# A change to a kernel

A Trainium2 kernel in Tile. Each change is traced through the code before it is run; then its result is given, and at the end why.

## The inputs

From the reference program:

~~~python
kernel_name = 'mk_conv_preact_d2_conv_nhwc128_61e03d'
~~~

The reference program's inputs, by name, type and shape:

~~~text
x: float32 [32, 56, 56, 128]
L0_conv_rpb_table: float32 [169, 4]
L0_conv_w_qkv: float32 [384, 128]
L0_conv_w_proj: float32 [128, 128]
L0_conv_b_proj: float32 [128]
L1_conv_w0: float32 [128, 128, 32]
L1_conv_w1: float32 [128, 128, 32]
L1_conv_W1: float32 [128, 512]
L1_conv_b1: float32 [512]
L1_conv_W2: float32 [512, 128]
L1_conv_b2: float32 [128]
~~~

## The kernel

This version passes the check below. Parts that the changes do not touch are left out, as marked.

~~~python
from contextlib import ExitStack
import numpy as np
import concourse.bass as bass
import concourse.tile as tile
from concourse import mybir
from concourse.masks import make_identity
from concourse._compat import with_exitstack
F32 = mybir.dt.float32
AF = mybir.ActivationFunctionType
ALU = mybir.AluOpType
AX = mybir.AxisListType
P = 128
S = 56
C = 128
WS = 7
SS = 3
SE = S + SS
NH = 4
HD = C // NH
WT = WS * WS
NWR = S // WS
RT = WS * S
NT = S * S
NM = 32
FF = 512
NF = FF // P
TC = 2 * S
NCH = NT // TC
NG = NT // (8 * S)
GT = 8 * S
NL = 4 * S
JP = 64
HB = 512
HALVES = (slice(0, P // 2), slice(P // 2, P))
SQRT_S = float(np.sqrt(float(S)))
QS = HD ** (-0.5)
FF_GROUPS = (HB, HB, HB, HB, HB, 320, 256)
FF_AT = (8, 9, 10, 12, 13, 14, 15)
KB = 32
CONV_BEGIN = NWR + 3
# ... lines 41 to 61 left out
):
    nc = tc.nc
    NB = x.shape[0]
    const = ctx.enter_context(tc.tile_pool(name="const", bufs=1))
    big = ctx.enter_context(tc.tile_pool(name="big", bufs=1))
    work = ctx.enter_context(tc.tile_pool(name="work", bufs=2))
    small = ctx.enter_context(tc.tile_pool(name="small", bufs=2))
    psum = ctx.enter_context(tc.tile_pool(name="psum", bufs=2, space=bass.MemoryType.PSUM))
    dram = ctx.enter_context(tc.tile_pool(name="dram", bufs=2, space=bass.MemoryType.DRAM))
    def bank(tag, bufs):
        return psum.tile([P, HB], F32, tag=tag, name=tag, bufs=bufs)
    def attn_bank():
        return bank("pa", 4)
    def conv_bank():
        return bank("pc", 4)
    def chunks_of(t, b, n0, n1):
        tok = t[b].rearrange("h w c -> (h w) c")
        wrap = (S - SS) // 2
        if n0 < wrap:
            e = min(n1, wrap)
            part = tok[SS * S + n0 * TC : SS * S + e * TC].rearrange("(n p) c -> p n c", p=TC)
            yield n0, e, slice(0, TC), part
        if n0 <= wrap < n1:
            yield wrap, wrap + 1, slice(0, S), t[b, S - 1].unsqueeze(1)
            yield wrap, wrap + 1, slice(S, TC), t[b, 0].unsqueeze(1)
        if n1 > wrap + 1:
            a = max(n0, wrap + 1)
            t0 = (2 * a + SS) % S * S
            part = tok[t0 : t0 + (n1 - a) * TC].rearrange("(n p) c -> p n c", p=TC)
            yield a, n1, slice(0, TC), part
    def halved(dst, lhsT, rhs, start=True, stop=True):
        for p in range(0, dst.shape[0], P // 2):
            ps = slice(p, min(p + P // 2, dst.shape[0]))
            nc.tensor.matmul(dst[ps], lhsT=lhsT[:, ps], rhs=rhs, start=start, stop=stop)
    def load_part(t, b, k):
        h = NCH // 2
        for a, e, p, src in chunks_of(x, b, k * h, (k + 1) * h):
            nc.sync.dma_start(t[p, a:e], src)
    def load_image(b, parts=2):
        t = big.tile([TC, NCH, C], F32, tag="xl", name="xl", bufs=2)
        for k in range(parts):
            load_part(t, b, k)
        return t
    xls = {0: load_image(0)}
    FIRST = ("gavg", "wqkv", "bproj")
    def const_load(shape, src, name):
        t = const.tile(shape, F32, tag=name, name=name)
        (nc.scalar if name in FIRST else nc.sync).dma_start(t, src)
        return t
    ident = const.tile([P, P], F32, tag="ident", name="ident")
    make_identity(nc, ident)
    ident_x = const.tile([TC, 2, SE], F32, tag="ident_x", name="ident_x")
    for r in range(2):
        nc.vector.tensor_copy(ident_x[:, r, :S], ident[:TC, r * S : (r + 1) * S])
        nc.vector.tensor_copy(ident_x[:, r, S:], ident[:TC, r * S : r * S + SS])
    gavg = const_load([P, P], group_avg, "gavg")
    wqkv = const_load([P, 3 * C], w_qkv_t, "wqkv")
    wproj = const_load([P, C], w_proj_t, "wproj")
    bproj = const_load([TC, C], b_proj.partition_broadcast(TC), "bproj")
    rpb = work.tile([P, 4, C], F32, tag="zT", name="rpb").rearrange("p n c -> p (n c)")
    rpb = rpb[:, : NH * WT].rearrange("p (h y x) -> p h y x", h=NH, y=WS)
    nc.vector.memset(rpb, 0.0)
    span = 2 * WS - 1
    with nc.allow_non_contiguous_dma(reason="relative position bias, once"):
        cols = work.tile([P, 4, C], F32, tag="zT", name="rpb_cols").rearrange("p n c -> p (n c)")
        cols = cols[:WS, : NH * span * WS].rearrange("p (h y x) -> p h y x", h=NH, y=span)
        for ix in range(WS):
            src = bass.AP(
                rpb_rev.tensor, rpb_rev.offset + WS - 1 - ix, [[span, NH * span], [1, WS]]
            )
            (nc.scalar if ix % 2 else nc.sync).dma_start(
# ... lines 133 to 139 left out
    mask_sb = work.tile([P, 4, C], F32, tag="res", name="mask").rearrange("p n c -> p (n c)")
# ... lines 141 to 143 left out
        rows = slice(hh * JP, hh * JP + WT)
        for k, src in enumerate((shift_mask[:, 0, 0:WT], shift_mask[:, 2, JP : JP + WT])):
            nc.sync.dma_start(mask_sb[rows, :, k], src.rearrange("r p j -> p r j"))
    NP = NWR // 2
    bm = const.tile([P, 2, 2, NP, 2, WT], F32, tag="bm", name="bm")
    nc.gpsimd.memset(bm, 0.0)
    rpb_f = rpb.rearrange("p (t u) y x -> p t u (y x)", u=2)
    def bias_and_mask(engine, r, t, half):
        rows = slice(half * JP, half * JP + WT)
        for k, p0, p1 in ((0, 0, NP - half), (1, NP - half, NP)):
            for p in range(p0, p1):
                engine.tensor_tensor(
                    bm[rows, r, t, p],
                    rpb_f[rows, t],
                    mask_sb[rows, r, k].unsqueeze(1).to_broadcast([WT, 2, WT]),
                    ALU.add,
                )
    for t in range(2):
        for half in range(2):
            bias_and_mask(nc.vector, 0, t, half)
    dct_w = const_load([TC, 2 * NM], dct, "dct_w")
    dct_h = const.tile([TC, 2 * NM], F32, tag="dct_h", name="dct_h")
# ... lines 166 to 168 left out
    idctw = const.tile([P, 2 * S], F32, tag="idctw", name="idctw")
    idcth = const.tile([P, S, 2], F32, tag="idcth", name="idcth")
    def back_weights(li):
        if li == 0:
            nc.gpsimd.memset(idctw, 0.0)
            nc.gpsimd.memset(idcth, 0.0)
        with nc.allow_non_contiguous_dma(reason="constant, once"):
            for blk in range(4 * li, 4 * li + 4):
                ls = slice(blk * NM // 2, (blk + 1) * NM // 2)
                modes = slice(blk // 2 * NM + blk % 2, (blk // 2 + 1) * NM, 2)
                nc.sync.dma_start(idctw[ls], idct_w[modes, li * 2 * S : (li + 1) * 2 * S])
                src = idct_h.rearrange("p (h r) -> p h r", r=4)[modes, :, 2 * li : 2 * li + 2]
                nc.sync.dma_start(idcth[ls, : S - SS], src[:, SS:])
                nc.sync.dma_start(idcth[ls, S - SS :], src[:, :SS])
    w1sb = const.tile([P, NM, C], F32, tag="w1sb", name="w1sb")
    w0sb = const.tile([P, NM, C], F32, tag="w0sb", name="w0sb")
    def mix_weights(k):
        dst, src = ((w1sb, w1), (w0sb, w0))[k // 4]
        m = slice(k % 4 * NM // 4, (k % 4 + 1) * NM // 4)
        nc.gpsimd.memset(dst[:, m.start, :1], 0.0)
        nc.sync.dma_start(dst[:, m], src[:, m])
    wff1 = const.tile([P, FF], F32, tag="wff1", name="wff1")
    b1sb = const.tile([P, NF], F32, tag="b1sb", name="b1sb")
    wff2 = const.tile([P, NF, C], F32, tag="wff2", name="wff2")
    b2sb = const.tile([P, C], F32, tag="b2sb", name="b2sb")
    def ff_weights():
        nc.sync.dma_start(wff1, W1)
        nc.sync.dma_start(b1sb, b1.rearrange("(f p) -> p f", p=P))
        nc.sync.dma_start(wff2, W2.rearrange("(f p) o -> p f o", p=P))
        nc.sync.dma_start(b2sb, b2.partition_broadcast(P))
    mhalf = const.tile([P, 1], F32, tag="mhalf", name="mhalf")
    nc.gpsimd.memset(mhalf, -0.5)
    gmean = const.tile([TC, P], F32, tag="gmean", name="gmean")
    nc.gpsimd.memset(gmean, 1.0 / (4 * NT))
    k_sb = big.tile([P, 2, NWR, WT], F32, tag="k", name="k")
    heads = const.tile([P, 2], F32, tag="heads", name="heads")
    nc.vector.memset(heads, 0.0)
    for h in range(NH):
        nc.vector.memset(heads[h * HD : (h + 1) * HD, h % 2 : h % 2 + 1], 1.0)
    q_sb = big.tile([P, RT + JP - WT], F32, tag="q", name="q")
    nc.gpsimd.memset(q_sb, 0.0)
    v_sb = [big.tile([P, NP, C], F32, tag=f"v{i}", name=f"v{i}") for i in range(3)]
    a_sb = [big.tile([P, NH, NP, WT], F32, tag=f"a{i}", name=f"a{i}") for i in range(2)]
    own_sb = big.tile([P, 2, NH * NP, KB], F32, tag="own_blocks", name="own_blocks")
    off_sb = big.tile([P, 2, NH * NP, KB], F32, tag="off_blocks", name="off_blocks")
    nc.gpsimd.memset(own_sb, 0.0)
    nc.gpsimd.memset(off_sb, 0.0)
    class Image:
        pass
    def image_begin(b):
        im = Image()
        im.b = b
        im.half = b not in xls
        im.x = load_image(b, 1) if im.half else xls.pop(b)
        im.xw, im.eT = {}, {}
        im.st = small.tile([P, NWR, 6], F32, tag="st0", name="st0", bufs=2)
        im.part = small.tile([TC, 2, C // 4, NWR], F32, tag="part", name="part", bufs=1)
        im.scr = dram.tile([S, S, C], F32, tag="scr", name="scr", bufs=2)
        return im
    def image_groups(im, i):
        pt = [conv_bank() if i % 4 else attn_bank() for _ in range(2)]
        pts = [
            p[:, : n * S].rearrange("p (j r s) -> p j r s", r=n, s=WS) for p, n in zip(pt, (8, 6))
        ]
        for c in range(7):
            nc.tensor.transpose(
                pts[c // 4][:, :, 2 * (c % 4) : 2 * (c % 4) + 2],
                im.x[:, WS * i // 2 + c],
                ident_x[:, :, SS:].rearrange("p r (j s) -> p j r s", s=WS),
            )
        for k in range(2):
            im.xw[i + k] = big.tile([P, RT + JP - WT], F32, tag="xw", name="xw", bufs=10)
            nc.gpsimd.memset(im.xw[i + k][:, RT:], 0.0)
            xw = im.xw[i + k][:, :RT]
            dst = xw.rearrange("p (j r s) -> p j r s", r=WS, s=WS)
            if k:
                nc.scalar.copy(dst[:, :, 0], pts[0][:, :, WS])
                nc.scalar.copy(
                    dst[:, :, 1:].rearrange("p j r s -> p j (r s)"),
                    pts[1].rearrange("p j r s -> p j (r s)"),
                )
            else:
                nc.scalar.copy(
                    dst.rearrange("p j r s -> p j (r s)"),
                    pts[0][:, :, :WS].rearrange("p j r s -> p j (r s)"),
                )
            nc.vector.bn_stats(im.st[:, i + k], xw)
        if im.b > 1:
            image_bias(im, i)
    def image_bias(im, i):
        n0, n1 = WS * i // 2, WS * (i + 2) // 2
        for a, e in ((n0, n0 + 4), (n0 + 4, n1)):
            piece = im.x[:, a:e]
            nc.gpsimd.tensor_tensor(
                piece, piece, bproj.unsqueeze(1).to_broadcast([TC, e - a, C]), ALU.add
            )
    stat = const.tile([P, C // 4], F32, tag="stat", name="stat")
    nc.vector.memset(stat, 0.0)
    def image_norm(im):
        GR = C // 16
        def average(out, src):
            sums = small.tile([P, GR], F32, tag="gsums", name="gsums", bufs=2)
            nc.vector.tensor_reduce(
                sums, src.rearrange("p (g c) -> p g c", c=4), axis=AX.X, op=ALU.add
            )
            nc.vector.tensor_scalar(
                out.rearrange("p (g c) -> p g c", c=4),
                sums.unsqueeze(2).to_broadcast([P, GR, 4]),
                0.25,
                None,
                ALU.mult,
            )
        yield
        nc.vector.bn_aggr(stat[:, 0:2], im.st)
        turned = small.tile([P, 32], F32, tag="turned", name="turned", bufs=2)
        nc.vector.transpose(turned, stat)
        mean = small.tile([P, 2, 32], F32, tag="gmeans", name="gmeans", bufs=2)
        average(mean[:, 0], turned)
        nc.vector.tensor_tensor(turned, turned, mean[:, 0], ALU.subtract)
        nc.vector.tensor_tensor(turned, turned, turned, ALU.mult)
        average(mean[:, 1], turned)
        back = small.tile([P, 2, 32], F32, tag="back", name="back", bufs=2)
        nc.vector.transpose(
            back.rearrange("p k c -> p (k c)"), mean.rearrange("p k c -> p (k c)")
        )
        gm = back[:, 0, 0:1]
        nc.vector.tensor_scalar(im.xw[0][:, RT : RT + 1], gm, -1.0, None, ALU.mult)
        ve = small.tile([P, 1], F32, tag="ve", name="ve")
        nc.vector.scalar_tensor_tensor(
            out=ve, in0=back[:, 0, 1:2], scalar=1e-5, in1=back[:, 1, 0:1], op0=ALU.add, op1=ALU.add
        )
        rstd = small.tile([P, 1], F32, tag="rstd0", name="rstd0")
        nc.gpsimd.tensor_tensor(rstd, ve, mhalf, ALU.pow)
        im.w = work.tile([P, 3 * C], F32, tag="wn", name="wn")
        im.bias = small.tile([P, 5], F32, tag="bqkv", name="bqkv")
        yield
        nb = small.tile([P, 1], F32, tag="nb0", name="nb0")
        nc.vector.scalar_tensor_tensor(
            out=nb, in0=gm, scalar=-1.0, in1=rstd, op0=ALU.mult, op1=ALU.mult
        )
        nc.scalar.mul(im.w, wqkv, rstd)
        yield
        pb = attn_bank()
        halved(pb[:, 0:1], wqkv[:, 2 * C :], nb)
        nc.vector.tensor_copy(im.bias[:, 2:3], pb[:, 0:1])
        yield
    def attn_qk(im, i, first):
        n = RT if i else RT + 1
        q, src = q_sb, im.xw[i][:, :n]
        pq = attn_bank()
        halved(pq[:, :n], im.w[:, 0:C], src)
        if i == 0:
            nc.scalar.mul(im.bias[:, 0:1], pq[:, RT:n], QS)
        nc.scalar.activation(
            q[:, :RT], pq[:, :RT], AF.Identity, bias=im.bias[:, 0:1], scale=QS
        )
        pk = attn_bank()
        halved(pk[:, :n], im.w[:, C : 2 * C], src)
        if i == 0:
            for u in range(2):
                nc.scalar.mul(im.bias[:, 3 + u : 4 + u], pk[:, RT:n], heads[:, u : u + 1])
        pk3 = pk[:, :RT].rearrange("p (w j) -> p w j", j=WT)
        nc.scalar.activation(
            k_sb[:, 0], pk3, AF.Identity, bias=im.bias[:, 3:4], scale=heads[:, 0:1]
        )
        if first:
            nc.scalar.activation(
                k_sb[:, 1], pk3, AF.Identity, bias=im.bias[:, 4:5], scale=heads[:, 1:2]
            )
        else:
            nc.vector.tensor_scalar(
                k_sb[:, 1], pk3, heads[:, 1:2], im.bias[:, 4:5], ALU.mult, ALU.add
            )
    def attn_v(im, i, r):
        pv = attn_bank()
        for w in range(NWR):
            hs = HALVES[w % 2]
            j = w // 2
            nc.tensor.matmul(
                pv[hs, j * C : (j + 1) * C],
                lhsT=im.xw[i][:, w * WT : w * WT + JP],
                rhs=im.w[:, 2 * C : 3 * C],
                start=True,
                stop=True,
            )
        nc.scalar.copy(v_sb[r % 3].rearrange("j p c -> j (p c)"), pv)
    def attn_scores(im, i, r):
        q, a = q_sb, a_sb[r % 2]
        ps = [attn_bank(), attn_bank()]
        for pr in range(NP):
            for hp in range(2):
                cs = HALVES[hp]
                for e in range(2):
                    w = 2 * pr + e
                    nc.tensor.matmul(
                        ps[hp][HALVES[e], pr * 2 * WT : (pr + 1) * 2 * WT],
                        lhsT=q[cs, w * WT : w * WT + JP],
# ... lines 366 to 376 left out
    def attn_max(r):
        a3 = a_sb[r % 2].rearrange("p t w j -> p (t w) j")
        mx = small.tile([P, 2 * NWR], F32, tag="mx", name="mx")
        nc.vector.tensor_reduce(mx, a3, axis=AX.X, op=ALU.max)
        nc.gpsimd.tensor_tensor(
            a3, a3, mx.unsqueeze(2).to_broadcast([P, 2 * NWR, WT]), ALU.subtract
        )
    def attn_exp(r):
        a2 = a_sb[r % 2].rearrange("p t w j -> p (t w j)")
        nc.scalar.activation(a2, a2, AF.Exp)
    def attn_divide(r, turn):
        a3 = a_sb[r % 2].rearrange("p t w j -> p (t w) j")
        sm = small.tile([P, 2 * NWR], F32, tag="sm", name="sm")
        nc.vector.tensor_reduce(sm, a3, axis=AX.X, op=ALU.add)
        rs = small.tile([P, 2 * NWR], F32, tag="rs", name="rs")
        nc.vector.reciprocal(rs, sm)
        turn()
        for dst in (off_sb, own_sb):
            for k, (j0, n) in enumerate(((0, KB), (KB, WT - KB))):
                nc.gpsimd.tensor_tensor(
                    dst[:, k, :, :n],
                    a3[:, :, j0 : j0 + n],
                    rs.unsqueeze(2).to_broadcast([P, 2 * NWR, n]),
                    ALU.mult,
                )
        for p in range(0, P, JP):
            lo, hi = slice(p, p + KB), slice(p + KB, p + JP)
            nc.sync.dma_start(own_sb[lo, 1], off_sb[hi, 0])
            nc.sync.dma_start(own_sb[hi, 0], off_sb[lo, 1])
    def attn_transpose(im, i):
        eT = work.tile([P, NH * NP, JP], F32, tag="eT", name="eT")
        nc.vector.transpose(eT.rearrange("p t (k j) -> p k t j", k=2), own_sb)
        im.eT[i] = eT
    def attn_values(im, i, r):
        v = v_sb[r % 3]
        po = [attn_bank(), attn_bank()]
        HALF = RT // 2
        po4 = [p[:, :HALF].rearrange("p (r n s) -> p n r s", r=WS, s=WS) for p in po]
        eT = im.eT.pop(i)
        for pr in range(NP):
            for h in range(NH):
                for u in range(2):
                    ks = slice(u * JP, u * JP + WT)
                    nc.tensor.matmul(
                        po4[u][h * HD : (h + 1) * HD, pr],
                        lhsT=v[ks, pr, h * HD : (h + 1) * HD],
                        rhs=eT[ks, h * NP + pr, :WT],
                        start=True,
                        stop=True,
                    )
        if i % 2 == 0:
            im.oT = work.tile([P, 2 * RT], F32, tag="oT", name="oT")
        oT = im.oT
        oTr = oT[:, i % 2 * RT : (i % 2 + 1) * RT].rearrange("p (r x) -> p r x", x=S)
        for u in range(2):
            src = po[u][:, :HALF].rearrange("p (r f x) -> p r f x", r=WS, f=NP)
            n = NP - u
            dst = bass.AP(
                oTr.tensor,
                oTr[:, :, SS + u * WS :].offset,
                [oTr.ap[0], [S, WS], [2 * WS, n], [1, WS]],
            )
            parts = [(dst, src[:, :, :n])]
            if u:
                parts += [
                    (oTr[:, :, S - WS + SS :], src[:, :, n, : WS - SS]),
                    (oTr[:, :, 0:SS], src[:, :, n, WS - SS :]),
                ]
            for d, f in parts:
                if u:
                    nc.vector.tensor_scalar(d, f, im.bias[:, 2:3], None, ALU.add)
                else:
                    nc.scalar.activation(d, f, AF.Identity, bias=im.bias[:, 2:3])
    def attn_project(im, i):
        oT = im.oT
        n0, n1 = WS * i // 2, WS * (i + 1) // 2
        base = i // 2 * WS
        pp = attn_bank()
        for n in range(n0, n1):
            halved(
                pp[:TC, (n - n0) * C : (n - n0 + 1) * C],
                oT[:, (n - base) * TC : (n - base + 1) * TC],
                wproj,
            )
        piece = im.x[:, n0:n1]
        nc.vector.tensor_tensor(
            piece,
            pp[:TC, : (n1 - n0) * C].rearrange("p (n c) -> p n c", c=C),
            piece,
            ALU.add,
        )
        nc.sync.dma_start(
            im.scr[2 * n0 : 2 * n1].rearrange("(n r) w c -> (r w) n c", r=2), piece
        )
    def attn_sums(im, i):
        n0, n1 = WS * i // 2, WS * (i + 1) // 2
        piece = im.x[:, n0:n1]
        nc.vector.tensor_reduce(
            im.part[:, 0, :, i],
            piece.rearrange("p n (g c) -> p g n c", c=4),
            axis=AX.XY,
            op=ALU.add,
        )
        yield
        sq = work.tile([P, 4, C], F32, tag="z", name="sq", bufs=3)[:TC, : n1 - n0]
        nc.scalar.activation(sq, piece, AF.Square)
        nc.vector.tensor_reduce(
            im.part[:, 1, :, i],
            sq.rearrange("p n (g c) -> p g n c", c=4),
            axis=AX.XY,
            op=ALU.add,
        )
        yield
    def fourier_stats(im):
        tot = small.tile([TC, 2, C // 4], F32, tag="tot", name="tot")
        nc.vector.tensor_reduce(
            tot.rearrange("p k g -> p (k g)"),
            im.part.rearrange("p k g i -> p (k g) i")[:, :, : NWR - 1],
            axis=AX.X,
            op=ALU.add,
        )
        yield
        pg = attn_bank()
        rows = (tot, im.part[:, :, :, NWR - 1])
        for k, t in enumerate(rows):
            t = t.rearrange("p k g -> p (k g)")
            halved(pg[:, : C // 2], gmean, t, start=(k == 0), stop=(k == 1))
        own = small.tile([P, 2, C // 4], F32, tag="own", name="own", bufs=1)
        nc.vector.scalar_tensor_tensor(
            out=own,
            in0=pg[:, : C // 2].rearrange("p (k g) -> p k g", k=2),
            scalar=4.0,
            in1=gavg.rearrange("p (g c) -> p g c", c=4)[:, :, 0]
            .unsqueeze(1)
            .to_broadcast([P, 2, C // 4]),
            op0=ALU.mult,
            op1=ALU.mult,
        )
        ms = small.tile([P, 2], F32, tag="ms", name="ms")
        nc.vector.tensor_reduce(ms, own, axis=AX.X, op=ALU.add)
        nm2 = small.tile([P, 1], F32, tag="nm2", name="nm2")
        nc.vector.scalar_tensor_tensor(
            out=nm2, in0=ms[:, 0:1], scalar=-1.0, in1=ms[:, 0:1], op0=ALU.mult, op1=ALU.mult
        )
        ve = small.tile([P, 1], F32, tag="ve1", name="ve1")
        nc.vector.scalar_tensor_tensor(
            out=ve, in0=nm2, scalar=1e-5, in1=ms[:, 1:2], op0=ALU.add, op1=ALU.add
        )
        rstd = small.tile([P, 1], F32, tag="rstd1", name="rstd1")
        nc.gpsimd.tensor_tensor(rstd, ve, mhalf, ALU.pow)
        shift = small.tile([P, 1], F32, tag="shift", name="shift")
        nc.vector.scalar_tensor_tensor(
            out=shift, in0=ms[:, 0:1], scalar=-SQRT_S, in1=rstd, op0=ALU.mult, op1=ALU.mult
        )
        im.rstd, im.shift = rstd, shift
        im.zT, im.zscr = {}, {}
        yield
    CH = 7
    def transform(im, width, g):
        if g == 0:
            y = big.tile([P, NM * S + JP - S], F32, tag="y", name="y", bufs=2)
            nc.gpsimd.memset(y[:, NM * S :], 0.0)
            if width:
                im.yw = y
            else:
                im.yh = y
        y = im.yw if width else im.yh
        if width:
            tok = im.x[:, CH * g : CH * (g + 1)]
        else:
            tok = im.cols.pop(g)
        dct_sb = dct_w if width else dct_h
        py = conv_bank()
        for c in range(CH):
            for hs in HALVES:
                nc.tensor.matmul(
                    py[hs, c * 2 * NM : (c + 1) * 2 * NM],
                    lhsT=tok[:, c, hs],
                    rhs=dct_sb,
                    start=True,
                    stop=True,
                )
        y = y[:, : NM * S].rearrange("p (k s) -> p k s", s=S)
        nc.scalar.mul(
            y[:, :, 2 * CH * g : 2 * CH * (g + 1)].rearrange("p k (n r) -> p k n r", r=2),
            py[:, : 2 * CH * NM].rearrange("p (n k r) -> p k n r", k=NM, r=2),
            im.rstd,
        )
        if g == NCH // CH - 1:
            nc.scalar.activation(y[:, 0], y[:, 0], AF.Identity, bias=im.shift)
    def load_columns(im, g):
        t = work.tile([TC, CH, C], F32, tag="htok", name="htok", bufs=2)
        src = im.scr.rearrange("h (n r) c -> r h n c", r=2)
        for r in range(2):
            nc.sync.dma_start(t[r * S : (r + 1) * S], src[r, :, CH * g : CH * (g + 1)])
        im.cols[g] = t
    def mix(im, width, g):
        y, wmix = (im.yw, w0sb) if width else (im.yh, w1sb)
        if g == 0:
            im.zscr[width] = dram.tile([S, 2, NM // 2, C], F32, tag="zscr", name="zscr", bufs=3)
# ... lines 577 to 587 left out
        z = work.tile([P, 4, C], F32, tag="z", name="z", bufs=3)
# ... lines 589 to 593 left out
    LINES = [(l, min(16, S - l)) for l in range(0, S, 16)]
    def load_modes(im, width, g):
        l0, n = LINES[g]
        zT = work.tile([P, 4, C], F32, tag="zT", name="zT", bufs=2)
        nc.sync.dma_start(
            zT[:, : n // 4],
            im.zscr[width][l0 : l0 + n].rearrange("(m r) u k c -> (r u k) m c", r=4),
        )
        im.zT[width, g] = zT
    def modes_back(im, width, g):
        if not width and g == 0:
            im.xf = big.tile([P, S, S], F32, tag="xf", name="xf", bufs=2)
# ... lines 606 to 630 left out
    def ff_in(im, g):
        t0, n = sum(FF_GROUPS[:g]), FF_GROUPS[g]
        k, last = n // P, n % P
        xff = im.xf.rearrange("p r w -> p (r w)")
        scr_tok = im.scr.rearrange("h w c -> (h w) c")
        res = work.tile([P, 4, C], F32, tag="res", name="res")
        nc.sync.dma_start(
            res[:, :k], scr_tok[t0 : t0 + k * P].rearrange("(n p) c -> p n c", p=P)
        )
        if last:
            nc.sync.dma_start(res[:last, k], scr_tok[t0 + k * P : t0 + n])
        for c0, c1, m in ((0, k, P), (k, k + 1, last)):
            if m:
                nc.gpsimd.tensor_tensor(
                    res[:m, c0:c1],
                    res[:m, c0:c1],
                    b2sb[:m].unsqueeze(1).to_broadcast([m, c1 - c0, C]),
                    ALU.add,
                )
        im.res = res
        im.hid = []
        for f in range(NF):
            ph = conv_bank()
            halved(ph[:, :n], wff1[:, f * P : (f + 1) * P], xff[:, t0 : t0 + n])
            hf = work.tile([P, HB], F32, tag="hid", name="hid", bufs=NF)
            nc.scalar.activation(hf[:, :n], ph[:, :n], AF.Relu, bias=b1sb[:, f : f + 1])
            im.hid.append(hf)
    def ff_out(im, g):
        t0, n = sum(FF_GROUPS[:g]), FF_GROUPS[g]
        k, last = n // P, n % P
# ... lines 661 to 673 left out
        parts = [(0, k, P), (k, k + 1, last)]
# ... lines 675 to 701 left out
    images = {}
    def row(r):
        return (images[r // NWR], r % NWR) if 0 <= r < NB * NWR else (None, 0)
    def fourier(cycle):
        b, c = divmod(cycle - CONV_BEGIN, NWR)
        return [(images[b - k], c + k * NWR) for k in (1, 0) if 0 <= b - k < NB]
    def back_groups(c):
        if c in (5, 6, 7, 8):
            return [(c >= 7, (c + 1) % 2 * 2 + j) for j in range(2)]
        return []
    def load_back(cycle):
        for im, c in fourier(cycle):
            for width, g in back_groups(c):
                load_modes(im, width, g)
    def nothing():
        while True:
            yield
    def start_stats(im):
        im.stats = fourier_stats(im)
        im.cols = {}
        next(im.stats)
    def load_first(cycle):
        for im, c in fourier(cycle):
            if c == 0:
                load_columns(im, 0)
                load_columns(im, 1)
    def divide_and_turn(cycle):
        def turn():
            im, i = row(cycle - 2)
            if im:
                attn_transpose(im, i)
        if row(cycle - 1)[0]:
            attn_divide(cycle - 1, turn)
        else:
            turn()
    def halves_first(cycle, norm):
        begins = [im for im, c in fourier(cycle) if c == 0]
        for im in begins:
            if cycle > CONV_BEGIN:
                start_stats(im)
        last, j = row(cycle - 4)
        sums = attn_sums(last, j) if last and cycle > CONV_BEGIN else nothing()
        if not begins:
            divide_and_turn(cycle)
        next(sums)
        im, i = row(cycle)
        if begins:
            next(sums)
            divide_and_turn(cycle)
        if im:
            attn_qk(im, i, False)
        if has_ff(cycle):
            next(norm, None)
        if not begins:
            next(sums)
        for im, c in fourier(cycle):
            if c in FF_AT:
                ff_in(im, FF_AT.index(c))
    def has_ff(cycle):
        return any(c in FF_AT for _, c in fourier(cycle))
    def half_columns(cycle, rest=False):
        for im, c in fourier(cycle):
            if rest and c != 3:
                continue
            if c == 0:
                next(im.stats)
                for g in range(4):
                    transform(im, True, g)
            elif c in (1, 2):
                for g in (2 * c - 2, 2 * c - 1):
                    transform(im, False, g)
                    if c == 1:
                        load_columns(im, g + 2)
            elif c == 3:
                for g in range(2):
                    mix(im, False, g + 2 * rest)
            elif c in (4, 5):
                for g in (2 * c - 8, 2 * c - 7):
                    mix(im, True, g)
    def quarters(cycle):
        def back():
            for im, c in fourier(cycle):
                for width, g in back_groups(c):
                    modes_back(im, width, g)
        if not has_ff(cycle):
            back()
        im, i = row(cycle)
        if im:
            attn_scores(im, i, cycle)
        if has_ff(cycle):
            back()
    def eighths(cycle):
        im, i = row(cycle - 3)
        if im:
            attn_values(im, i, cycle - 3)
    def next_groups(cycle):
        b, i = divmod(cycle, NWR)
        if b + 1 < NB:
            for j in ({4: (0, 2), 5: (4, 6)} if b == 0 else {6: (0, 2, 4, 6)}).get(i, ()):
                image_groups(images[b + 1], j)
    def last_out(cycle):
        for im, c in fourier(cycle):
            if c in FF_AT:
                ff_out(im, FF_AT.index(c))
    def halves_last(cycle, norm):
        im, i = row(cycle)
        if im:
            attn_v(im, i, cycle)
        if has_ff(cycle):
            half_columns(cycle)
        half_columns(cycle, True)
        load_back(cycle + 1)
        next_begin(cycle)
        load_first(cycle)
        next(norm, None)
        if row(cycle)[0]:
            attn_exp(cycle)
        im, j = row(cycle - 3)
        if im:
            last_out(cycle)
            attn_project(im, j)
    def next_begin(cycle):
        b, i = divmod(cycle, NWR)
        if b + 1 < NB and i == 3:
            images[b + 1] = image_begin(b + 1)
        if b + 1 < NB and i == 4 and images[b + 1].half:
            load_part(images[b + 1].x, b + 1, 1)
    def first_rows(cycle, norm):
        im, i = row(cycle)
        if im:
            attn_qk(im, i, True)
        if cycle:
            attn_exp(cycle - 1)
        im3, i3 = row(cycle - 3)
        if im3:
            attn_values(im3, i3, cycle - 3)
        divide_and_turn(cycle)
        if im:
            attn_scores(im, i, cycle)
            attn_max(cycle)
        if im3:
            attn_project(im3, i3)
        next(norm, None)
        last, j = row(cycle - 4)
        if last:
            for _ in attn_sums(last, j):
                pass
        if im:
            attn_v(im, i, cycle)
        if cycle < NWR // 2:
            image_bias(im, 2 * cycle)
        elif cycle >= NWR - 2 and cycle < NWR + 2:
            image_bias(images[1], 2 * (cycle - NWR + 2))
        if cycle in (4, 5):
            for half in range(2):
                bias_and_mask(nc.gpsimd, 1, cycle - 4, half)
        next_begin(cycle)
        next_groups(cycle)
        if cycle == 0 and NB > 1:
            xls[1] = load_image(1)
        if 1 < cycle < 10:
            mix_weights(cycle - 2)
        if cycle in (6, 7):
            back_weights(cycle - 6)
        if cycle == 8:
            ff_weights()
        if cycle == CONV_BEGIN - 1:
            start_stats(im3)
            for _ in attn_sums(im3, i3):
                pass
            attn_exp(cycle)
    ET = mybir.EngineType
    with tc.manual_schedule(engines={ET.PE, ET.Activation, ET.DVE, ET.Pool}):
        images[0] = image_begin(0)
        for i in range(0, NWR, 2):
            image_groups(images[0], i)
        norm = image_norm(images[0])
        for _ in range(3):
            next(norm)
        for cycle in range(NB * NWR + CONV_BEGIN + FF_AT[-1] - NWR + 1):
            if cycle < CONV_BEGIN:
                first_rows(cycle, norm)
            else:
                halves_first(cycle, norm)
                if not row(cycle - 3)[0]:
                    half_columns(cycle)
                    half_columns(cycle, True)
                    load_first(cycle)
                    last_out(cycle)
                    quarters(cycle)
                    load_back(cycle + 1)
                    continue
                if not has_ff(cycle):
                    half_columns(cycle)
                eighths(cycle)
                quarters(cycle)
                if not has_ff(cycle):
                    next(norm, None)
                if row(cycle)[0]:
                    attn_max(cycle)
                next_groups(cycle)
                halves_last(cycle, norm)
            b, i = divmod(cycle, NWR)
            if i == (NWR - 2 if b else NWR - 3) and b + 1 < NB:
                norm = image_norm(images[b + 1])
                next(norm, None)
def _constants():
    inner, edge = np.zeros(WS, np.int64), (np.arange(WS) >= WS - SS).astype(np.int64)
    mask = np.zeros((2, 3, P, WT), np.float32)
    for r, rows in enumerate((inner, edge)):
        for s in range(3):
            for half in range(2):
                cols = edge if (s == 2 and half == 1) else inner
                region = (2 * rows[:, None] + cols[None, :]).reshape(-1)
                m = np.where(region[:, None] != region[None, :], -100.0, 0.0)
                mask[r, s, half * JP : half * JP + WT] = m
    gavg = np.kron(np.eye(C // 4), np.full((4, 4), 0.25)).astype(np.float32)
    n = np.arange(S)
    d = np.cos(np.pi * (n[None, :] + 0.5) * np.arange(NM)[:, None] / S) * np.sqrt(2.0 / S)
    d[0] = np.sqrt(1.0 / S)
    two, four = np.eye(2), np.eye(4)
    dct = np.einsum("rq,kw->rwkq", two, d).reshape(TC, 2 * NM)
    idct_w = np.einsum("rq,kw->rkqw", four, d).reshape(4 * NM, NL)
    idct_h = np.einsum("rq,kh->rkhq", four, d).reshape(4 * NM, NL)
    out = {"shift_mask": mask, "group_avg": gavg, "dct": dct}
    out |= {"idct_w": idct_w, "idct_h": idct_h}
    return {k: np.ascontiguousarray(v, dtype=np.float32) for k, v in out.items()}
def kernel(**inputs):
# ... lines 930 to 948 left out
    for name, a in given.items():
        a = np.ascontiguousarray(a)
        arrays[f"in_{name}_dram"] = a
        args.append(
            nc.dram_tensor(
# ... lines 954 to 956 left out
    args.append(nc.dram_tensor("out_0_dram", x.shape, F32, kind="ExternalOutput").ap())
# ... lines 958 to 962 left out
~~~

## The check

Each version is built for the chip and then run in the instruction-level simulator with its race detector on. The run must end, and the outputs must be finite and agree with the reference within bounds. A version can fail by a data race, a semaphore race, a deadlock, NaN or inf, wrong values, a read of memory that it has not written, or a refusal by the build. The simulator fills memory that was never written with NaN and refuses most reads of bytes that still belong to an earlier tile. Tile gives a tile its slot at its first write; tiles of one tag take their slots in the order in which the code first writes them, while other ready work may be reordered; a deadlock over slots is found when the kernel is built.

## Change 1, to the kernel above

~~~diff
--- before.py
+++ after.py
@@ -3,7 +3,6 @@
 import concourse.bass as bass
 import concourse.tile as tile
 from concourse import mybir
-from concourse.masks import make_identity
 from concourse._compat import with_exitstack
 F32 = mybir.dt.float32
 AF = mybir.ActivationFunctionType
@@ -14,7 +13,6 @@
 C = 128
 WS = 7
 SS = 3
-SE = S + SS
 NH = 4
 HD = C // NH
 WT = WS * WS
@@ -93,27 +91,41 @@
         for p in range(0, dst.shape[0], P // 2):
             ps = slice(p, min(p + P // 2, dst.shape[0]))
             nc.tensor.matmul(dst[ps], lhsT=lhsT[:, ps], rhs=rhs, start=start, stop=stop)
-    def load_part(t, b, k):
-        h = NCH // 2
-        for a, e, p, src in chunks_of(x, b, k * h, (k + 1) * h):
-            nc.sync.dma_start(t[p, a:e], src)
-    def load_image(b, parts=2):
-        t = big.tile([TC, NCH, C], F32, tag="xl", name="xl", bufs=2)
-        for k in range(parts):
-            load_part(t, b, k)
+    def load_tokens(im, i):
+        n0, n1 = WS * i // 2, WS * (i + 1) // 2
+        t = work.tile([TC, 4, C], F32, tag="xr", name="xr", bufs=2)
+        for a, e, p, src in chunks_of(x, im.b, n0, n1):
+            nc.sync.dma_start(t[p, a - n0 : e - n0], src)
+        im.xr[i] = t
+    def add_bias(im, i):
+        n = WS * (i + 1) // 2 - WS * i // 2
+        piece = im.xr[i][:, :n]
+        nc.gpsimd.tensor_tensor(
+            piece, piece, bproj.unsqueeze(1).to_broadcast([TC, n, C]), ALU.add
+        )
+    HW = S // 2
+    def load_columns_of(dst, b, k, w0, w1, both=False):
+        rows = slice(k * (S - KB), k * (S - KB) + KB)
+        for cb in range(C // KB):
+            cs = slice(cb * KB, (cb + 1) * KB)
+            (nc.scalar if both and cb % 2 else nc.sync).dma_start(dst[cs], x[b, rows, w0:w1, cs])
+    def load_quarter(b, k, u):
+        t = work.tile([P, HW, KB], F32, tag="xin", name="xin", bufs=1)
+        load_columns_of(t, b, k, u * HW, (u + 1) * HW)
         return t
-    xls = {0: load_image(0)}
+    xins = {}
+    for k in range(2):
+        first = big.tile([P, NM * S + JP - S], F32, tag="y", name="xin_first", bufs=2)
+        first = first[:, : S * KB].rearrange("p (w c) -> p w c", w=S)
+        load_columns_of(first, 0, k, 0, S, True)
+        for u in range(2):
+            xins[0, k, u] = first[:, u * HW : (u + 1) * HW]
+    x1 = big.tile([TC, NCH, C], F32, tag="x1", name="x1")
     FIRST = ("gavg", "wqkv", "bproj")
     def const_load(shape, src, name):
         t = const.tile(shape, F32, tag=name, name=name)
         (nc.scalar if name in FIRST else nc.sync).dma_start(t, src)
         return t
-    ident = const.tile([P, P], F32, tag="ident", name="ident")
-    make_identity(nc, ident)
-    ident_x = const.tile([TC, 2, SE], F32, tag="ident_x", name="ident_x")
-    for r in range(2):
-        nc.vector.tensor_copy(ident_x[:, r, :S], ident[:TC, r * S : (r + 1) * S])
-        nc.vector.tensor_copy(ident_x[:, r, S:], ident[:TC, r * S : r * S + SS])
     gavg = const_load([P, P], group_avg, "gavg")
     wqkv = const_load([P, 3 * C], w_qkv_t, "wqkv")
     wproj = const_load([P, C], w_proj_t, "wproj")
@@ -218,50 +230,42 @@
     def image_begin(b):
         im = Image()
         im.b = b
-        im.half = b not in xls
-        im.x = load_image(b, 1) if im.half else xls.pop(b)
-        im.xw, im.eT = {}, {}
+        im.half, im.xw, im.xr, im.eT = {}, {}, {}, {}
         im.st = small.tile([P, NWR, 6], F32, tag="st0", name="st0", bufs=2)
         im.part = small.tile([TC, 2, C // 4, NWR], F32, tag="part", name="part", bufs=1)
         im.scr = dram.tile([S, S, C], F32, tag="scr", name="scr", bufs=2)
         return im
-    def image_groups(im, i):
-        pt = [conv_bank() if i % 4 else attn_bank() for _ in range(2)]
-        pts = [
-            p[:, : n * S].rearrange("p (j r s) -> p j r s", r=n, s=WS) for p, n in zip(pt, (8, 6))
-        ]
-        for c in range(7):
-            nc.tensor.transpose(
-                pts[c // 4][:, :, 2 * (c % 4) : 2 * (c % 4) + 2],
-                im.x[:, WS * i // 2 + c],
-                ident_x[:, :, SS:].rearrange("p r (j s) -> p j r s", s=WS),
-            )
-        for k in range(2):
-            im.xw[i + k] = big.tile([P, RT + JP - WT], F32, tag="xw", name="xw", bufs=10)
-            nc.gpsimd.memset(im.xw[i + k][:, RT:], 0.0)
-            xw = im.xw[i + k][:, :RT]
-            dst = xw.rearrange("p (j r s) -> p j r s", r=WS, s=WS)
+    ROWS = (KB, KB + SS)
+    def turn_quarter(im, k, u):
+        slot = WS * ROWS[k]
+        if u == 0:
+            im.half[k] = big.tile(
+                [P, NWR * WS * ROWS[1] + JP - WT], F32, tag="xw", name="xw", bufs=3
+            )
+            nc.gpsimd.memset(im.half[k][:, NWR * slot : NWR * slot + JP - WT], 0.0)
+        slots = im.half[k][:, : NWR * slot].rearrange("p (j h s) -> p s j h", j=NWR, s=WS)
+        slots = slots[:, :, :, :KB]
+        xin = xins.pop((im.b, k, u)).rearrange("p (m s) c -> p s m c", s=WS)
+        m0, m1 = u * NP, (u + 1) * NP
+        nc.vector.transpose(slots[:, : WS - SS, m0:m1], xin[:, SS:])
+        if u == 0:
+            nc.vector.transpose(slots[:, WS - SS :, NWR - 1], xin[:, :SS, 0])
+            nc.vector.transpose(slots[:, WS - SS :, : NP - 1], xin[:, :SS, 1:])
+        else:
+            nc.vector.transpose(slots[:, WS - SS :, m0 - 1 : m1 - 1], xin[:, :SS])
             if k:
-                nc.scalar.copy(dst[:, :, 0], pts[0][:, :, WS])
-                nc.scalar.copy(
-                    dst[:, :, 1:].rearrange("p j r s -> p j (r s)"),
-                    pts[1].rearrange("p j r s -> p j (r s)"),
+                a, b = (
+                    t[:, : NWR * WS * n].rearrange("p (j h s) -> p j h s", j=NWR, s=WS)
+                    for t, n in zip((im.half[0], im.half[1]), ROWS)
                 )
-            else:
-                nc.scalar.copy(
-                    dst.rearrange("p j r s -> p j (r s)"),
-                    pts[0][:, :, :WS].rearrange("p j r s -> p j (r s)"),
-                )
-            nc.vector.bn_stats(im.st[:, i + k], xw)
-        if im.b > 1:
-            image_bias(im, i)
-    def image_bias(im, i):
-        n0, n1 = WS * i // 2, WS * (i + 2) // 2
-        for a, e in ((n0, n0 + 4), (n0 + 4, n1)):
-            piece = im.x[:, a:e]
-            nc.gpsimd.tensor_tensor(
-                piece, piece, bproj.unsqueeze(1).to_broadcast([TC, e - a, C]), ALU.add
-            )
+                nc.gpsimd.tensor_copy(b[:, :, KB:], a[:, :, :SS])
+        im.first = (SS * WS, WS * WS)
+        windows = im.half[k][:, : NWR * slot].rearrange("p (j t) -> p j t", j=NWR)
+        for i in range(NP):
+            t0 = im.first[k] + i * WT
+            im.xw[NP * k + i] = windows[:, :, t0 : t0 + WT]
+    def row_stats(im, i):
+        nc.vector.bn_stats(im.st[:, i], im.xw[i])
     stat = const.tile([P, C // 4], F32, tag="stat", name="stat")
     nc.vector.memset(stat, 0.0)
     def image_norm(im):
@@ -292,7 +296,8 @@
             back.rearrange("p k c -> p (k c)"), mean.rearrange("p k c -> p (k c)")
         )
         gm = back[:, 0, 0:1]
-        nc.vector.tensor_scalar(im.xw[0][:, RT : RT + 1], gm, -1.0, None, ALU.mult)
+        im.mean = small.tile([P, 1], F32, tag="mean0", name="mean0")
+        nc.vector.tensor_scalar(im.mean, gm, -1.0, None, ALU.mult)
         ve = small.tile([P, 1], F32, tag="ve", name="ve")
         nc.vector.scalar_tensor_tensor(
             out=ve, in0=back[:, 0, 1:2], scalar=1e-5, in1=back[:, 1, 0:1], op0=ALU.add, op1=ALU.add
@@ -312,41 +317,41 @@
         halved(pb[:, 0:1], wqkv[:, 2 * C :], nb)
         nc.vector.tensor_copy(im.bias[:, 2:3], pb[:, 0:1])
         yield
-    def attn_qk(im, i, first):
-        n = RT if i else RT + 1
-        q, src = q_sb, im.xw[i][:, :n]
-        pq = attn_bank()
-        halved(pq[:, :n], im.w[:, 0:C], src)
+    def attn_qk(im, i):
+        def product(part):
+            p = attn_bank()
+            w = im.w[:, part * C : (part + 1) * C]
+            halved(p[:, :RT].rearrange("p (j t) -> p j t", t=WT), w, im.xw[i])
+            if i == 0:
+                halved(p[:, RT : RT + 1], w, im.mean)
+            return p
+        pq = product(0)
         if i == 0:
-            nc.scalar.mul(im.bias[:, 0:1], pq[:, RT:n], QS)
+            nc.scalar.mul(im.bias[:, 0:1], pq[:, RT : RT + 1], QS)
         nc.scalar.activation(
-            q[:, :RT], pq[:, :RT], AF.Identity, bias=im.bias[:, 0:1], scale=QS
-        )
-        pk = attn_bank()
-        halved(pk[:, :n], im.w[:, C : 2 * C], src)
+            q_sb[:, :RT], pq[:, :RT], AF.Identity, bias=im.bias[:, 0:1], scale=QS
+        )
+        pk = product(1)
         if i == 0:
             for u in range(2):
-                nc.scalar.mul(im.bias[:, 3 + u : 4 + u], pk[:, RT:n], heads[:, u : u + 1])
-        pk3 = pk[:, :RT].rearrange("p (w j) -> p w j", j=WT)
-        nc.scalar.activation(
-            k_sb[:, 0], pk3, AF.Identity, bias=im.bias[:, 3:4], scale=heads[:, 0:1]
-        )
-        if first:
+                nc.scalar.mul(
+                    im.bias[:, 3 + u : 4 + u], pk[:, RT : RT + 1], heads[:, u : u + 1]
+                )
+        for u in range(2):
             nc.scalar.activation(
-                k_sb[:, 1], pk3, AF.Identity, bias=im.bias[:, 4:5], scale=heads[:, 1:2]
-            )
-        else:
-            nc.vector.tensor_scalar(
-                k_sb[:, 1], pk3, heads[:, 1:2], im.bias[:, 4:5], ALU.mult, ALU.add
+                k_sb[:, u],
+                pk[:, :RT].rearrange("p (w j) -> p w j", j=WT),
+                AF.Identity,
+                bias=im.bias[:, 3 + u : 4 + u],
+                scale=heads[:, u : u + 1],
             )
     def attn_v(im, i, r):
         pv = attn_bank()
         for w in range(NWR):
-            hs = HALVES[w % 2]
-            j = w // 2
+            t0 = w * WS * ROWS[i // NP] + im.first[i // NP] + i % NP * WT
             nc.tensor.matmul(
-                pv[hs, j * C : (j + 1) * C],
-                lhsT=im.xw[i][:, w * WT : w * WT + JP],
+                pv[HALVES[w % 2], w // 2 * C : (w // 2 + 1) * C],
+                lhsT=im.half[i // NP][:, t0 : t0 + JP],
                 rhs=im.w[:, 2 * C : 3 * C],
                 start=True,
                 stop=True,
@@ -458,11 +463,11 @@
                 oT[:, (n - base) * TC : (n - base + 1) * TC],
                 wproj,
             )
-        piece = im.x[:, n0:n1]
+        piece = x1[:, n0:n1]
         nc.vector.tensor_tensor(
             piece,
             pp[:TC, : (n1 - n0) * C].rearrange("p (n c) -> p n c", c=C),
-            piece,
+            im.xr.pop(i)[:, : n1 - n0],
             ALU.add,
         )
         nc.sync.dma_start(
@@ -470,14 +475,13 @@
         )
     def attn_sums(im, i):
         n0, n1 = WS * i // 2, WS * (i + 1) // 2
-        piece = im.x[:, n0:n1]
+        piece = x1[:, n0:n1]
         nc.vector.tensor_reduce(
             im.part[:, 0, :, i],
             piece.rearrange("p n (g c) -> p g n c", c=4),
             axis=AX.XY,
             op=ALU.add,
         )
-        yield
         sq = work.tile([P, 4, C], F32, tag="z", name="sq", bufs=3)[:TC, : n1 - n0]
         nc.scalar.activation(sq, piece, AF.Square)
         nc.vector.tensor_reduce(
@@ -486,7 +490,6 @@
             axis=AX.XY,
             op=ALU.add,
         )
-        yield
     def fourier_stats(im):
         tot = small.tile([TC, 2, C // 4], F32, tag="tot", name="tot")
         nc.vector.tensor_reduce(
@@ -542,7 +545,7 @@
                 im.yh = y
         y = im.yw if width else im.yh
         if width:
-            tok = im.x[:, CH * g : CH * (g + 1)]
+            tok = x1[:, CH * g : CH * (g + 1)]
         else:
             tok = im.cols.pop(g)
         dct_sb = dct_w if width else dct_h
@@ -713,9 +716,6 @@
         for im, c in fourier(cycle):
             for width, g in back_groups(c):
                 load_modes(im, width, g)
-    def nothing():
-        while True:
-            yield
     def start_stats(im):
         im.stats = fourier_stats(im)
         im.cols = {}
@@ -734,29 +734,30 @@
             attn_divide(cycle - 1, turn)
         else:
             turn()
+    def tokens(cycle):
+        im, i = row(cycle - 2)
+        if im:
+            load_tokens(im, i)
+            add_bias(im, i)
     def halves_first(cycle, norm):
         begins = [im for im, c in fourier(cycle) if c == 0]
         for im in begins:
             if cycle > CONV_BEGIN:
                 start_stats(im)
         last, j = row(cycle - 4)
-        sums = attn_sums(last, j) if last and cycle > CONV_BEGIN else nothing()
-        if not begins:
-            divide_and_turn(cycle)
-        next(sums)
+        if last and cycle > CONV_BEGIN:
+            attn_sums(last, j)
+        divide_and_turn(cycle)
         im, i = row(cycle)
-        if begins:
-            next(sums)
-            divide_and_turn(cycle)
         if im:
-            attn_qk(im, i, False)
+            attn_qk(im, i)
         if has_ff(cycle):
             next(norm, None)
-        if not begins:
-            next(sums)
         for im, c in fourier(cycle):
             if c in FF_AT:
                 ff_in(im, FF_AT.index(c))
+        for im in begins:
+            next(im.stats)
     def has_ff(cycle):
         return any(c in FF_AT for _, c in fourier(cycle))
     def half_columns(cycle, rest=False):
@@ -764,7 +765,6 @@
             if rest and c != 3:
                 continue
             if c == 0:
-                next(im.stats)
                 for g in range(4):
                     transform(im, True, g)
             elif c in (1, 2):
@@ -796,9 +796,11 @@
             attn_values(im, i, cycle - 3)
     def next_groups(cycle):
         b, i = divmod(cycle, NWR)
-        if b + 1 < NB:
-            for j in ({4: (0, 2), 5: (4, 6)} if b == 0 else {6: (0, 2, 4, 6)}).get(i, ()):
-                image_groups(images[b + 1], j)
+        if b + 1 < NB and NP - 1 <= i < 2 * NP - 1:
+            im, k = images[b + 1], i - NP + 1
+            turn_quarter(im, k // 2, k % 2)
+            for j in ((), (0, 1), (2, 3), (4, 5, 6, 7))[k]:
+                row_stats(im, j)
     def last_out(cycle):
         for im, c in fourier(cycle):
             if c in FF_AT:
@@ -822,14 +824,15 @@
             attn_project(im, j)
     def next_begin(cycle):
         b, i = divmod(cycle, NWR)
-        if b + 1 < NB and i == 3:
-            images[b + 1] = image_begin(b + 1)
-        if b + 1 < NB and i == 4 and images[b + 1].half:
-            load_part(images[b + 1].x, b + 1, 1)
+        if b + 1 < NB and NP - 2 <= i < 2 * NP - 2:
+            k = i - NP + 2
+            if k == 0:
+                images[b + 1] = image_begin(b + 1)
+            xins[b + 1, k // 2, k % 2] = load_quarter(b + 1, k // 2, k % 2)
     def first_rows(cycle, norm):
         im, i = row(cycle)
         if im:
-            attn_qk(im, i, True)
+            attn_qk(im, i)
         if cycle:
             attn_exp(cycle - 1)
         im3, i3 = row(cycle - 3)
@@ -844,21 +847,15 @@
         next(norm, None)
         last, j = row(cycle - 4)
         if last:
-            for _ in attn_sums(last, j):
-                pass
+            attn_sums(last, j)
         if im:
             attn_v(im, i, cycle)
-        if cycle < NWR // 2:
-            image_bias(im, 2 * cycle)
-        elif cycle >= NWR - 2 and cycle < NWR + 2:
-            image_bias(images[1], 2 * (cycle - NWR + 2))
+        tokens(cycle)
         if cycle in (4, 5):
             for half in range(2):
                 bias_and_mask(nc.gpsimd, 1, cycle - 4, half)
         next_begin(cycle)
         next_groups(cycle)
-        if cycle == 0 and NB > 1:
-            xls[1] = load_image(1)
         if 1 < cycle < 10:
             mix_weights(cycle - 2)
         if cycle in (6, 7):
@@ -867,14 +864,16 @@
             ff_weights()
         if cycle == CONV_BEGIN - 1:
             start_stats(im3)
-            for _ in attn_sums(im3, i3):
-                pass
+            attn_sums(im3, i3)
             attn_exp(cycle)
     ET = mybir.EngineType
     with tc.manual_schedule(engines={ET.PE, ET.Activation, ET.DVE, ET.Pool}):
         images[0] = image_begin(0)
-        for i in range(0, NWR, 2):
-            image_groups(images[0], i)
+        for k in range(2):
+            for u in range(2):
+                turn_quarter(images[0], k, u)
+            for i in range(NP * k, NP * k + NP):
+                row_stats(images[0], i)
         norm = image_norm(images[0])
         for _ in range(3):
             next(norm)
@@ -899,6 +898,7 @@
                     next(norm, None)
                 if row(cycle)[0]:
                     attn_max(cycle)
+                tokens(cycle)
                 next_groups(cycle)
                 halves_last(cycle, norm)
             b, i = divmod(cycle, NWR)
~~~

### Trace

1. The diff, in order.
- `ident`, `ident_x`, `SE` and `make_identity` go.
- Tag `xl` (2 × 14336 B) goes. In come `xr` (`[TC,4,C]`, 2 slots), `xin` (`[P,28,32]`, 1 slot) and `x1` (`[TC,NCH,C]`, 1 slot). Image 0 is staged in two tiles of tag `y`.
- `image_groups` becomes `turn_quarter` plus `row_stats`. Tag `xw` becomes 3 slots of 1975 columns.
- `im.mean` replaces column `RT` of `xw[0]`.
- `attn_qk` reads 3-D windows; `attn_v` reads `im.half`. The second k write moves to Activation.
- `attn_project`, `attn_sums` and `transform` use `x1`. `attn_sums` is no longer a generator.
- `tokens(cycle)` is added. `next(im.stats)` moves to the end of `halves_first`.
- `next_groups` turns one quarter at each of i = 3, 4, 5, 6. `next_begin` loads at i = 2, 3, 4, 5.
- The startup calls change. The line that starts `image_norm` for the next image is not in the diff.

2. Space. Removed: 28672 + 10·407·4 = 16280, plus 512 and 472, giving 45936 B per partition. Added: 14336 + 4096 + 3584 + 3·7900 = 23700, giving 45716 B. The big tiles shrink by 220 B; `mean0` is a `[P,1]` tile of tag-padding size. Space is not a worry.

3. Does the transpose put pixels where the windows want them? The load puts partition cb·32+h, free (w, c). A VectorE transpose works on 32×32 blocks, so the result is partition cb·32+c, innermost h. Both sides are `[P,4,4,32]` for `xin[:, SS:]`. Column w = 7m+s goes to w−3: s≥3 lands in window m at s−3, s<3 in window m−1 at s+4. For u=0, m=0 goes to window 7 and m=1..3 to windows 0..2. For u=1, global m=4..7 goes to 3..6, which is `m0 - 1 : m1 - 1`. All eight windows are covered.

4. Rows. Half 0 holds rows 0..31; row block i starts at row 7i+3, and offset 21 + 49i ends at 217 for i=3, within 224. Half 1 holds 24..55; block 4 starts at row 31, local 7, offset 49. Block 7 needs local rows 28..34; 32..34 are image rows 0..2, supplied by `nc.gpsimd.tensor_copy(b[:, :, KB:], a[:, :, :SS])`, both `[P,8,3,7]`. Correct.

5. Can `attn_v` overrun into unwritten columns? Half 0, w=7, i=3: 1568+21+147 = 1736, plus 64 is 1800; the memset covers 1792..1806. Half 1: 1715+49+147 = 1911, plus 64 is 1975, exactly the tile's end and the memset's end. Covered.

6. `xw` slots: b0h0, b0h1, b1h0, then b1h1 takes b0h0's slot at cycle 5. Image 0's row 3 last reads half 0 in cycle 3. b2h0 takes b0h1's slot at cycle 11, after row 7 in cycle 7. No cycle over slots.

7. `xin` has one slot, and in `first_rows` `next_begin(3)` loads quarter 1 before `next_groups(3)` turns quarter 0. Does this lock? The DMA of quarter 1 waits for quarter 0's transposes. Those sit on VectorE and wait only on quarter 0's DMA, issued in cycle 2; nothing between the two calls needs the new quarter. It is a delay only.

8. `xr`: row r is loaded at cycle r+2 and popped by `attn_project` at r+3, so two slots hold it. `x1`: at cycle 11 `half_columns(11)` reads it before `halves_last` projects row 8 into it; at cycle 19 `has_ff` holds, yet `half_columns` still precedes `attn_project`. Program order fits the dependencies.

9. Stats of image 1: at cycle 19 `start_stats` reduces rows 0..6, `attn_sums` then writes row 7, and `next(im.stats)` comes last. Row 7 is written before its read.

10. `product(part)`: the rhs is `[P,8,49]` = 392 columns, and column 392 comes from `im.mean`; both lie in one bank of 512. Each is a closed start/stop product, so clearing bits between them loses nothing. The k halves read PSUM on ScalarE, which is legal. `bn_stats` on a `[P,8,49]` view: the Trainium skill does not say whether its form is restricted.

11. Now the norm's timing. Who writes `im.st` before `nc.vector.bn_aggr(stat[:, 0:2], im.st)`? For image 0 the startup writes rows 0..7 and only then makes the generator. That is fine.

12. Image 1. `for j in ((), (0, 1), (2, 3), (4, 5, 6, 7))[k]`, with k = i−3: cycle 3 none, cycle 4 rows 0,1, cycle 5 rows 2,3, cycle 6 rows 4..7. The driver keeps `if i == (NWR - 2 if b else NWR - 3)`: for b=0 that is i=5. At the end of cycle 5 a new generator is made and `next(norm, None)` takes it to its first `yield`, just before `bn_aggr`.

13. Cycle 6 is below `CONV_BEGIN` = 11, so `first_rows(6, norm)` runs. Its `next(norm, None)` stands after `attn_project` and before `attn_v`, `tokens`, `next_begin` and `next_groups`. This call issues `bn_aggr` over all of `st[:, 0:8]` of image 1. Only rows 0..3 have been written; `turn_quarter(im, 1, 1)` and `row_stats` 4..7 come later in the same cycle. The old table `{4: (0, 2), 5: (4, 6)}` finished in cycle 5, which is what made i=5 right.

14. Could something else fill or reorder it? `st0` has `bufs=2` and image 1's tile is only the second, so its slot has no earlier tile. VectorE is in the manual schedule, and a read coded before a write is kept before it. Nothing memsets `im.st`. The branch is taken: unchanged passing lines used `images[1]` unconditionally in cycles 6..9, so NB ≥ 2. Columns 4..7 are thus never-written memory at the read.

15. For b ≥ 1 the generator is made at the end of i=6, after `next_groups`, so later images are in order. Only image 1 is hit.

16. Left out: parts of `attn_scores`, `mix`, `modes_back`, `ff_out` and `kernel`; nothing above rests on them.

17. Weighing: layout, slots and sums hold. The one certain fault, on every schedule, is the aggregate over 24 unwritten floats per partition in cycle 6. The memory holds the simulator's NaN, so it would otherwise spread to image 1's mean, `rstd` and weights. The read of unwritten memory is met first; the forecast is that class, with NaN as its possible label.

Verdict before the run: it reads memory that it has not written, or goes out of bounds (chance of passing: 4 in 100).

### Result

The version read memory that it had not written, or went out of bounds.

~~~text
RuntimeError: Attempt to read data for sbuf tensor st0_393 (id: 64) accessed memory that's partially uninitialized
~~~

## Trying a fix

Step 13 found this fault: `st0_393` is a tile of tag `st0`, and it is partially uninitialized because `bn_aggr` reads `st[:, 0:8]` in cycle 6 before `row_stats` 4..7. Calling `next_groups` first supplies them; delaying the generator would leave `im.w` unwritten at `attn_qk` in cycle 8.

~~~diff
--- before.py
+++ after.py
@@ -845,4 +845,5 @@
         if im3:
             attn_project(im3, i3)
+        next_groups(cycle)
         next(norm, None)
         last, j = row(cycle - 4)
@@ -856,5 +857,4 @@
                 bias_and_mask(nc.gpsimd, 1, cycle - 4, half)
         next_begin(cycle)
-        next_groups(cycle)
         if 1 < cycle < 10:
             mix_weights(cycle - 2)
~~~

In cycle 6 all eight rows of image 1 now precede `bn_aggr`, and `im.w` is still scaled in cycle 7. Each quarter was loaded one cycle before its turn, and its transposes now precede the next load into the single `xin` slot. No space is added. Image 0's rows 4..7 are in the other half and keep their slot. The main risk is a second fault hidden later, in the left-out parts or the reordered sums. Chance of passing: 86 in 100.

The patched version passed the check.

The pass confirms the cure: in cycle 6 every row's statistics precede `bn_aggr`. It was not run on a chip. "delaying the generator would leave `im.w` unwritten" holds only if no advance is added; a later start with one extra `next(norm)` by cycle 7 is another place to mend. The move also puts the turns of cycles 4 and 5 ahead of the sums in program order, which only cycle 6 needed; nothing of the change is given up.

## Why change 1 failed

The rule comes from the code: all eight columns of an image's statistics must be written before the call that issues its aggregate. Before the change the table `{4: (0, 2), 5: (4, 6)}` ended in cycle 5, so a generator made at the end of that cycle was safe. A chip would likely be harmed (not run): the aggregate would take leftover bytes as row statistics and give image 1 a wrong mean and variance.

The trace in hindsight. Steps 12 and 13 decided it, and both hold. Recounted: 45936 and 45716 bytes, 1800 and 1975 columns, 24 floats, cycles 4, 5 and 6. One wording is false: step 14 calls the lines that used `images[1]` in cycles 6..9 unchanged, but the diff removes them (`image_bias(images[1], 2 * (cycle - NWR + 2))`). They stood in the passing kernel, so NB ≥ 2 still follows. The result settles the question of step 14, whether anything fills `im.st` earlier. The patched version's pass clears the doubt in step 10 over `bn_stats` on a `[P,8,49]` view, and the spaces, slots and layout of steps 2 to 9 as far as the simulator shows. The call order in step 7, load before turn, is specific to the failing version: in the patched version each turn in `first_rows` comes before the next quarter's load. In both, that load waits for the turn's transposes, since `xin` has one slot.

To carry over. When a change spreads or delays the writers of a tile over loop cycles, recheck the unchanged lines that start and advance the generator reading it, cycle by cycle and in call order within the cycle, with the first image apart from the later ones.
